# A change to a kernel

A Trainium2 kernel in raw Bass. Each change is traced through the code before it is run; then its result is given, and at the end why.

## The inputs

From the reference program:

~~~python
kernel_name = 'mk_adaln_ffn_d2_seqx_r8_5d6784'
~~~

The reference program's inputs, by name, type and shape:

~~~text
x: float32 [128, 32, 512]
cond_128: float32 [128, 128]
fside_S_0: float32 [32]
L0_cond_W0: float32 [128, 128]
L0_cond_b0: float32 [128]
L0_cond_W1: float32 [128, 128]
L0_cond_b1: float32 [128]
L0_cond_W2: float32 [128, 8]
L0_cond_b2: float32 [8]
L0_cond_weight: float32 [8, 32, 32, 1]
L0_cond_bias_k: float32 [8, 32]
L0_ffn_W_up: float32 [512, 512]
L0_ffn_gate_w: float32 [4, 512]
L0_ffn_expert_bias: float32 [4]
L0_ffn_lora_A: float32 [4, 8, 512]
L0_ffn_lora_B: float32 [4, 512, 8]
L1_cond_weight: float32 [32, 8, 9]
L1_cond_c_weight: float32 [32, 128]
L1_ffn_W_base: float32 [512, 512]
L1_ffn_b_base: float32 [512]
L1_ffn_W_gate: float32 [8, 512]
L1_ffn_A: float32 [8, 16, 512]
L1_ffn_B: float32 [8, 512, 16]
~~~

## The kernel

This version passes the check below. Parts that the changes do not touch are left out, as marked.

~~~python
from contextlib import ExitStack
import concourse.bass as bass
from concourse import mybir
ALU = mybir.AluOpType
ACT = mybir.ActivationFunctionType
AX_X = mybir.AxisListType.X
F32 = mybir.dt.float32
F32R = mybir.dt.float32r
U32 = mybir.dt.uint32
P = 128
B = 128
C = 32
H = 512
SPT = P // C
NT = B // SPT
NQ = 4
NM = H // NQ
KC = H // P
E0, R0 = 4, 8
Z0 = E0 * R0
E1, R1 = 8, 16
KATT = 8
TAPS = 9
GROUPS = 4
GC = C // GROUPS
NP = 8
NB = H // NP
PADB = NB + 1
GP = 2
CG = C // GP
WIN = 2 * NP
PADT = TAPS + 2 * (NP - 1)
HALF = H // 2
L0W = H + Z0 + E0
L1W = HALF + P + E1
# ... lines 36 to 40 left out
def adaln_ffn(nc, x, cond, fside, W0, b0, W1, b1, W2, b2, wmix, bias_k, w_up, gate_w,
# ... lines 42 to 45 left out
    mix_dram = nc.dram_tensor("agg_mix", [B, C * C], F32, kind="Internal").ap()
    with ExitStack() as ctx:
# ... lines 48 to 53 left out
        ps_mix, ps_conv, ps_turn, ps_ct = (bank(n) for n in ("ps_mix", "ps_conv", "ps_turn", "ps_ct"))
        ps_up, ps_base = bank("ps_up", 2), bank("ps_base", 2)
        cond_s, W0_s, W1_s = sb("cond_s", [P, P]), sb("W0_s", [P, P]), sb("W1_s", [P, P])
        W2_s, b0_s, b1_s = sb("W2_s", [P, KATT]), sb("b0_s", [P, 1]), sb("b1_s", [P, 1])
        b2_s, fside_s = sb("b2_s", [P, KATT]), sb("fside_s", [P, GP])
        biask_s, wctx_s = sb("biask_s", [KATT, C]), sb("wctx_s", [C, P])
        wmix_s, wconv_s = sb("wmix_s", [C, KATT, C]), sb("wconv_s", [C, GC * TAPS])
# ... lines 61 to 63 left out
        lb_raw, b1m_raw = sb("lb_raw", [P, E0, NQ, R0]), sb("b1m_raw", [P, E1, NQ, R1])
# ... lines 65 to 69 left out
        iota8, iota_e = sb("iota8", [P, E1]), sb("iota_e", [P, E0, R0])
        condT, wctxT = sb("condT", [P, P]), sb("wctxT", [P, GP, NP, CG])
# ... lines 72 to 74 left out
        att, attT = sb("att", [P, KATT]), sb("attT", [KATT, P])
        att_spread = sb("att_spread", [P, NT, KATT])
        agg_b = sb("agg_b", [P, C])
        biasT = sb("biasT", [P, GP, B])
# ... lines 79 to 82 left out
        base_hi = sb("base_hi", [P, NQ, 2, L1W], F32R)
        base_lo = sb("base_lo", [P, NQ, 2, L1W], F32R)
        lb_w, lb_tmp = sb("lb_w", [3 * Z0, H], F32R), sb("lb_tmp", [3 * Z0, H], F32R)
        b1_hi, b1_lo = sb("b1_hi", [P, H], F32R), sb("b1_lo", [P, H], F32R)
        base_p, a1_p, g1_p = sb("base_p", [P, KC, H]), sb("a1_p", [P, H]), sb("g1_p", [E1, H])
        taps = sb("taps", [C, GC, PADT])
# ... lines 89 to 93 left out
        b1m_t = sb("b1m_t", [P, NQ, E1, R1])
        xt = sb("xt", [P, 2, H])
        prod, gsum = sb("prod", [P, C, KATT]), sb("gsum", [P, C])
        mix_w = sb("mix_w", [P, SPT, C])
        wk_s, mix_b = sb("wk_s", [KATT, C * C]), sb("mix_b", [B, C, C])
# ... lines 99 to 101 left out
        y32, y_hi, y_lo = sb("y32", [P, KC, P]), sb("y_hi", [P, KC, P], F32R), sb("y_lo", [P, KC, P], F32R)
# ... lines 103 to 116 left out
        in_cond, in_mlp = sem("in_cond"), [sem(f"in_mlp{n}") for n in range(3)]
        in_mix, in_bias, in_ctx, in_conv = sem("in_mix"), sem("in_bias"), sem("in_ctx"), sem("in_conv")
        in_rows, in_b1 = sem("in_rows"), sem("in_b1")
        in_up, in_base = [sem("in_up0"), sem("in_up1")], [sem("in_base0"), sem("in_base1")]
        in_small0, in_a1, in_fside, in_gate = sem("in_small0"), sem("in_a1"), sem("in_fside"), sem("in_gate")
        x_in = [sem("x_in0"), sem("x_in1")]
        rows_out, rows_in = sem("rows_out"), [sem("rows_in0"), sem("rows_in_rest")]
        xq_in, stored = [sem("xq_in0"), sem("xq_in1")], [sem("stored0"), sem("stored1")]
        ident_zero, ident_ready, consts_ready = sem("ident_zero"), sem("ident_ready"), sem("consts_ready")
        wctx_turned, wctx_copied, table_loaded = sem("wctx_turned"), sem("wctx_copied"), sem("table_loaded")
        masks_ready, taps_zero, taps_ready = sem("masks_ready"), sem("taps_zero"), sem("taps_ready")
        cond_turned, cond_copied = sem("cond_turned"), sem("cond_copied")
        ctx_done = sem("ctx_done")
# ... lines 130 to 133 left out
        aggb_ready, ctx_ready, attb_ready = sem("aggb_ready"), sem("ctx_ready"), sem("attb_ready")
# ... lines 135 to 137 left out
        wmix_copied, lane_copied, lb_copied, b1_copied = (sem("wmix_copied"), sem("lane_copied"),
                                                          sem("lb_copied"), sem("b1_copied"))
        fill_done, fill_hi, fill_lo = sem("fill_done"), sem("fill_hi"), sem("fill_lo")
        basep_ready, a1p_ready, g1p_ready = sem("basep_ready"), sem("a1p_ready"), sem("g1p_ready")
        prod_done, gsum_done, mixw_done = sem("prod_done"), sem("gsum_done"), sem("mixw_done")
        mix_done, y32_done, yhi_done, ylo_done = sem("mix_done"), sem("y32_done"), sem("yhi_done"), sem("ylo_done")
        up_done, gate0_step, z_ready, zt_done, zT_ready = (sem("up_done"), sem("gate0_step"), sem("z_ready"),
                                                           sem("zt_done"), sem("zT_ready"))
        upgate_done, basegate_done = sem("upgate_done"), sem("basegate_done")
        in_wk, mixb_done, mixb_ready, mixb_out, mix_in = (sem("in_wk"), sem("mixb_done"), sem("mixb_ready"),
                                                          sem("mixb_out"), sem("mix_in"))
        mix_zero, xtp_done = sem("mix_zero"), sem("xtp_done")
        lb_done, x1_done, x1b_done = sem("lb_done"), sem("x1_done"), sem("x1b_done")
        xqhi_done, xqlo_done, ct_done = sem("xqhi_done"), sem("xqlo_done"), sem("ct_done")
        conv_done, c32_done, chi_done, clo_done = sem("conv_done"), sem("c32_done"), sem("chi_done"), sem("clo_done")
# ... lines 153 to 155 left out
        zhi_done, slots_ready = sem("zhi_done"), sem("slots_ready")
        ht_done, hthi_done, htlo_done = sem("ht_done"), sem("hthi_done"), sem("htlo_done")
        delta_done, out_done = sem("delta_done"), sem("out_done")
        fills = []
# ... lines 160 to 166 left out
        LB_FILL = len(fills)
        fills.append(((lb_copied, 1), [lb_rep[:, q].rearrange("m a e r -> m (a e r)")
                                        for q in range(NQ)], NQ, NM, None, None))
        for k in range(KC):
            cols = slice(k * P, (k + 1) * P)
            fills.append(((basep_ready, KC), [base_p[:, dc, cols] for dc in range(KC)], KC, P,
                          base_hi[:, k, :, 0:HALF].rearrange("m j (k d) -> m j k d", k=2),
# ... lines 174 to 192 stand in the diff
            v = bank_of[n][0:parts, 0:cnt * width].rearrange("p (k d) -> p k d", k=cnt)
            if n == LB_FILL or n < NQ:
                v = v.rearrange("p k (j m) -> p k j m", j=2)
            elif len(hi.shape) == 4:
# ... lines 197 to 200 left out
        def once(tile):
            return not isinstance(tile, int) or 0 <= tile < NT
# ... lines 203 to 232 left out
        def mix_columns(half):
            return mix_b[:, :, half * C // 2:(half + 1) * C // 2].rearrange("b i o -> b o i")
        def move_x(eng, gp, b):
            eng.dma_start(xq[:, gp, b], x1s[b * C + gp * CG:b * C + (gp + 1) * CG]).then_inc(xq_in[gp], 16)
        block = ctx.enter_context(nc.Block())
        @block.sync
        def _(sp):
            def load_x(t, par):
                sp.dma_start(xt[:, par], x_rows[bass.ds(t * P, P), :]).then_inc(x_in[par], 16)
            def load_base(half):
                k2 = slice(half * KC // 2, (half + 1) * KC // 2)
                sp.dma_start(wbase_raw[:, k2], w_base.rearrange("(k p) h -> p k h", p=P)[:, k2])\
                    .then_inc(in_base[half], 16)
# ... lines 246 to 254 stand in the diff
                sp.dma_start(wup_raw[0:NB, q2], w_up.rearrange("(m j q) h -> j m q h", j=2, q=NQ)[0, :, q2])\
                    .then_inc(in_up[half], 16)
                if half == 0:
                    load_x(0, 0)
            sp.dma_start(wctx_s[:], wctx).then_inc(in_ctx, 16)
            sp.dma_start(wk_s[:], wmix.rearrange("k o i a -> k (o i a)")).then_inc(in_wk, 16)
            load_base(0)
            sp.wait_ge(aggb_ready, 1)
            sp.dma_start(rows_dram.rearrange("(b o) -> b o", b=B), agg_b[:]).then_inc(rows_out, 16)
            load_base(1)
            sp.wait_ge(rows_out, 16)
            sp.dma_start(rows[:, 0:EARLY], rows_dram[0:EARLY].partition_broadcast(P)).then_inc(rows_in[0], 16)
            load_x(1, 1)
            sp.dma_start(g1_raw[:], w_gate).then_inc(in_gate, 16)
            sp.dma_start(ebias_s[:], ebias.partition_broadcast(P)).then_inc(in_rows, 16)
            for g in range(GP):
                sp.dma_start(fside_s[:, g:g + 1], fside.rearrange("(g o a) -> g o a", g=GP, a=1)[g].unsqueeze(0)
                             .to_broadcast([NP, CG, 1])).then_inc(in_fside, 16)
# ... lines 273 to 282 stand in the diff
                    for gp in range(GP):
                        for b in range(SPT // 2 + gp):
                            move_x(sp, gp, b)
                if isinstance(i, int) and i < REST:
# ... lines 287 to 300 stand in the diff
                if once(i - 2):
                    sp.wait_ge(out_done, (i - 1) * 2)
                    sp.dma_start(out_rows[bass.ds((i - 2) * P, P), :], ot[:, par]).then_inc(stored[par], 16)
            iterate(sp, body)
            for par in range(2):
                sp.wait_ge(stored[par], 16 * (NT // 2))
        @block.gpsimd
        def _(pool):
# ... lines 309 to 314 left out
            for j in range(2):
                pool.dma_start(lb_raw[j * NB:(j + 1) * NB].rearrange("m e q r -> m e (q r)"),
                               lora_b.rearrange("e (m j q) r -> j m e (q r)", j=2, q=NQ)[j]).then_inc(in_small0, 16)
            pool.dma_start(wconv_s[:], wconv.rearrange("o i k -> o (i k)")).then_inc(in_conv, 16)
            pool.iota(iota8[:], [[1, E1]], base=0, channel_multiplier=0,
                      allow_small_or_imprecise_dtypes=True).then_inc(consts_ready, 1)
            pool.iota(iota_e[:], [[1, E0], [0, R0]], base=0, channel_multiplier=0,
                      allow_small_or_imprecise_dtypes=True).then_inc(consts_ready, 1)
            pool.memset(x1s[:], 0.0).then_inc(consts_ready, 1)
            pool.memset(mix_all[:], 0.0).then_inc(mix_zero, 1)
            def make_prod(t):
                after(pool, gsum_done, t * 2)
                pool.tensor_tensor(prod[:], wmix_t[:], att_b[:, bass.ds(t, 1), :].to_broadcast([P, C, KATT]),
                                   ALU.mult).then_inc(prod_done, 1)
            def order_x(t, par):
                pool.tensor_copy(xtp[:, par].rearrange("p (j r m) -> p j r m", j=2, r=NQ), columns_of(xt[:, par]))\
                    .then_inc(xtp_done, 1)
            pool.wait_ge(in_small0, 64)
# ... lines 333 to 340 stand in the diff
            make_prod(1)
            pool.dma_start(b1m_raw[:].rearrange("m e q r -> m e (q r)"),
                           bb1.rearrange("e (m q) r -> m e (q r)", q=NQ)).then_inc(in_b1, 16)
            def order_rows(to, w, done):
                for half in range(2):
                    cols = slice(half * HALF, (half + 1) * HALF)
                    cp = pool.tensor_copy(to[:, cols].rearrange("d (a k m) -> d a k m", a=2, k=NQ),
# ... lines 348 to 350 left out
            for dc in range(KC // 2):
                order_rows(base_p[:, dc], wbase_raw[:, dc], basep_ready)
            pool.wait_ge(y32_done, 1)
            pool.wait_ge(yhi_done, 1)
            pool.tensor_tensor(y_lo[:], y32[:], y_hi[:], ALU.subtract).then_inc(ylo_done, 1)
# ... lines 356 to 364 stand in the diff
            pool.tensor_copy(b1m_t[:], b1m_raw[:].rearrange("m e q r -> m q e r")).then_inc(b1_copied, 1)
            def body(i, par):
                if once(i - 1):
                    for gp in range(GP):
                        pool.wait_ge(xqhi_done, 2 * i - 1 + gp)
                        pool.wait_ge(xq_in[gp], i * XQ)
                        pool.tensor_tensor(xq_lo[:, gp], xq[:, gp], xq_hi[:, gp], ALU.subtract)\
                            .then_inc(xqlo_done, 1)
                    if isinstance(i, int) and i == 1:
                        pool.wait_ge(in_rows, 32)
                    if once(i + 1):
                        pool.wait_ge(x_in[1 - par], (i + par) * 8 + 16)
                    pool.wait_ge(x1_done, 2 * i)
                    after(pool, out_done, (i - 2) * 2)
                    for j in range(2):
                        pool.tensor_tensor(columns_of(x1b[:, 1 - par])[:, j], shifted(j), columns_of(bbase_s[:])[:, j],
                                           ALU.add).then_inc(x1b_done, 1)
                if isinstance(i, int) and i + 3 < SOON:
                    make_prod(i + 3)
                if once(i + 1):
# ... lines 385 to 391 stand in the diff
            iterate(pool, body)
        @block.scalar
# ... lines 394 to 409 stand in the diff
            act.activation(ex[:, 0:1], ident[:, 0:1], ACT.Exp).then_inc(table_loaded, 1)
            def high_part(n):
                act.wait_ge(fill_done, n + 1)
                if n == LB_FILL:
                    v = fill_bank(n, 3 * Z0)
                    act.activation(lora_columns(lb_w[0:2 * Z0]), v[0:2 * Z0], ACT.Copy).then_inc(fill_hi, 1)
                    act.activation(lora_columns(lb_tmp[2 * Z0:]), v[2 * Z0:], ACT.Copy).then_inc(fill_hi, 1)
                else:
                    act.activation(fills[n][4], fill_bank(n), ACT.Copy).then_inc(fill_hi, 1)
            def x_high(i, gp):
                act.wait_ge(xq_in[gp], i * XQ)
                after(act, conv_done, 2 * i - 3 + gp)
                act.activation(xq_hi[:, gp], xq[:, gp], ACT.Copy).then_inc(xqhi_done, 1)
            def z_high(t):
                act.wait_ge(zt_done, t + 1)
                act.activation(zT[:], ps_turn[0:3 * Z0, 0, 0:P], ACT.Copy).then_inc(zhi_done, 1)
            def conv_out(t):
                act.wait_ge(conv_done, 2 * t + 1)
                after(act, ct_done, 2 * t - 1)
                for b in range(SPT):
                    cols = slice(b * NB, (b + 1) * NB)
                    act.activation(c32[:, 0, cols], ps_of[0][:, 0, cols], ACT.Identity,
                                   bias=biasT[:, 0, bass.ds(t * SPT + b, 1)]).then_inc(c32_done, 1)
            def y_high(t):
                act.wait_ge(y32_done, t + 1)
                act.activation(y_hi[:], y32[:], ACT.Copy).then_inc(yhi_done, 1)
# ... lines 436 to 438 left out
            for n in range(LB_FILL):
                high_part(n)
            y_high(0)
            high_part(LB_FILL)
            act.wait_ge(taps_ready, 1)
            act.wait_ge(masks_ready, 6)
            windows = bass.AP(taps, 0, [[GC * PADT, C], [1, WIN], [PADT, GC], [1, NP]])
            for g in range(GP):
# ... lines 447 to 459 stand in the diff
                if once(i - 1):
                    conv_out(i - 1)
                if once(i):
                    z_high(i)
                if isinstance(i, int) and i == 0:
# ... lines 465 to 470 stand in the diff
                        act.activation(chunk_major(c_hi, gp), turned(gp), ACT.Copy).then_inc(chi_done, 1)
                if once(i):
                    act.wait_ge(x1_done, 2 * (i + 1))
                    for gp in range(GP):
                        for b in range(SPT // 2 + gp, SPT):
                            move_x(act, gp, b)
# ... lines 477 to 489 stand in the diff
            dve.wait_ge(ident_ready, 1)
            dve.tensor_reduce(quad[:], ident[:].rearrange("p (j r) -> p j r", j=SPT), AX_X, ALU.add)\
                .then_inc(masks_ready, 1)
            dve.tensor_reduce(lane4[:], ident[:].rearrange("p (t j) -> p j t", j=SPT), AX_X, ALU.add)\
                .then_inc(masks_ready, 1)
            dve.tensor_reduce(tile_of[:], ident[:].rearrange("p (t j) -> p t j", j=SPT), AX_X, ALU.add)\
# ... lines 496 to 499 left out
            dve.tensor_tensor(parity_of[:], group_of[:, 0:GP], group_of[:, GP:GROUPS], ALU.add).then_inc(masks_ready, 1)
            dve.memset(gl0[:], LOWEST).then_inc(masks_ready, 1)
            dve.memset(taps[:], 0.0).then_inc(taps_zero, 1)
            def low_part(n):
                dve.wait_ge(fill_hi, n + 1 + (n >= LB_FILL))
                if n == LB_FILL:
                    dve.tensor_tensor(lora_columns(lb_w[2 * Z0:]), fill_bank(n, 3 * Z0)[2 * Z0:],
                                      lora_columns(lb_tmp[2 * Z0:]), ALU.subtract).then_inc(fill_lo, 1)
                else:
                    dve.tensor_tensor(fills[n][5], fill_bank(n), fills[n][4], ALU.subtract).then_inc(fill_lo, 1)
            def mix_sums(t, half):
# ... lines 511 to 514 left out
                dve.tensor_reduce(gsum[:, o2], prod[:, o2], AX_X, ALU.add).then_inc(gsum_done, 1)
            def mix_blocks(t, half):
                if half == 0:
                    dve.wait_ge(gsum_done, t * 2 + 2)
                    after(dve, mix_done, t)
                b2 = slice(half * SPT // 2, (half + 1) * SPT // 2)
                dve.tensor_tensor(mix_w[:, b2], gsum[:].unsqueeze(1).to_broadcast([P, SPT // 2, C]),
                                  quad[:, b2].unsqueeze(2).to_broadcast([P, SPT // 2, C]), ALU.mult)\
                    .then_inc(mixw_done, 1)
            def y_sum(t):
# ... lines 525 to 528 left out
                dve.tensor_tensor(y32[:], ps_mix[:, 0].rearrange("p (k r) -> p k r", k=KC),
                                  rows[:, bass.ds(t * P, P)].unsqueeze(1).to_broadcast([P, KC, P]),
                                  ALU.add).then_inc(y32_done, 1)
            dve.wait_ge(cond_turned, 1)
            dve.tensor_copy(condT[:], ps_mix[:, 0, 0:P]).then_inc(cond_copied, 1)
# ... lines 534 to 537 left out
            dve.tensor_copy(lane_rep[:], lane4[:].unsqueeze(2).to_broadcast([P, SPT, C])).then_inc(lane_copied, 1)
            dve.wait_ge(in_mlp[2], 32)
            dve.wait_ge(mlp_done, 3)
            dve.tensor_tensor(lg[:], ps_mix[:, 0, 0:KATT], b2_s[:], ALU.add).then_inc(att_step, 1)
# ... lines 542 to 549 left out
            dve.wait_ge(att_step, 5)
            dve.wait_ge(masks_ready, 6)
            dve.tensor_tensor(att_spread[:], tile_of[:].unsqueeze(2).to_broadcast([P, NT, KATT]),
                              att[:].unsqueeze(1).to_broadcast([P, NT, KATT]), ALU.mult)\
# ... lines 554 to 563 stand in the diff
            dve.tensor_copy(wmix_t[:], ps_ct[:, 0, 0:KATT * C].rearrange("p (k o) -> p o k", k=KATT))\
                .then_inc(wmix_ready, 1)
# ... lines 566 to 571 stand in the diff
            mix_blocks(0, 1)
            for n in range(NQ - 1):
                low_part(n)
# ... lines 575 to 591 stand in the diff
                dve.tensor_tensor(hT_lo[:], ps_turn[:, 0, 0:P], hT_hi[:], ALU.subtract).then_inc(htlo_done, 1)
            def x1_sum(t, par):
                if isinstance(t, int) and t == 0:
                    dve.wait_ge(consts_ready, 3)
                after(dve, xq_in[0], t * XQ)
                after(dve, xq_in[1], t * XQ)
                after(dve, x1b_done, 2 * t)
                dve.wait_ge(xtp_done, t + 1)
                for j in range(2):
                    dve.wait_ge(lb_done, 2 * t + j + 1)
                    dve.tensor_tensor(shifted(j), ps_up[:, j, 0:HALF].rearrange("p (r m) -> p r m", r=NQ),
                                      xtp[:, par, j * HALF:(j + 1) * HALF].rearrange("p (r m) -> p r m", r=NQ),
                                      ALU.add).then_inc(x1_done, 1)
            def z_low(t):
                dve.wait_ge(zhi_done, t + 1)
                dve.tensor_tensor(zT[Z0:2 * Z0], ps_turn[Z0:2 * Z0, 0, 0:P], zT[Z0:2 * Z0], ALU.subtract)\
                    .then_inc(zT_ready, 1)
            def conv_sum(t):
                dve.wait_ge(conv_done, 2 * t + 2)
                after(dve, ct_done, 2 * t)
                dve.tensor_tensor(c32[:, 1].rearrange("p (b m) -> p b m", b=SPT),
                                  ps_of[1][:, 0, 0:HALF].rearrange("p (b m) -> p b m", b=SPT),
                                  biasT[:, 1, bass.ds(t * SPT, SPT)].unsqueeze(2).to_broadcast([P, SPT, NB]),
                                  ALU.add).then_inc(c32b_done, 1)
            def turn_c(t, gp):
                if gp == 0:
                    after(dve, clo_done, 2 * t)
                if gp == 0:
                    dve.wait_ge(c32_done, (t + 1) * SPT)
                else:
                    dve.wait_ge(c32b_done, t + 1)
                dve.transpose(ps_ct[:, 0, gp * HALF:(gp + 1) * HALF], c32[:, gp]).then_inc(ct_done, 1)
# ... lines 624 to 632 left out
            slots = ps_base[:, 0, L1W:L1W + E1]
            def body(i, par):
                if once(i - 2):
# ... lines 636 to 650 left out
                    dve.tensor_scalar(den[:], e2[:], 1.0, None, ALU.add).then_inc(gate1_step, 1)
# ... lines 652 to 657 left out
                    dve.scalar_tensor_tensor(route[:], slots, ix1[:, 0:1], r1[:], ALU.is_equal, ALU.add)\
                        .then_inc(gate1_step, 1)
                    dve.wait_ge(gate1_step, t * G1 + 5)
                    after(dve, ht_done, t)
                    dve.scalar_tensor_tensor(
# ... lines 663 to 668 stand in the diff
                        .then_inc(gate0_step, 1)
                    dve.wait_ge(gate0_step, i * G0 + 1)
                    if soon(i + 2) and once(i - 2):
                        mix_sums(i + 2, 0)
# ... lines 673 to 682 left out
                    after(dve, zt_done, i)
                    dve.scalar_tensor_tensor(zm[:], iota_e[:].rearrange("p e r -> p (e r)").unsqueeze(1)
                                             .to_broadcast([P, 3, Z0]), ix0[:, 0:1],
                                             ps_up[:, 1, HALF:HALF + Z0].unsqueeze(1).to_broadcast([P, 3, Z0]),
# ... lines 687 to 695 stand in the diff
                if once(i):
# ... lines 697 to 706 stand in the diff
                    dve.wait_ge(chi_done, i * 2)
                    for gp in range(GP):
                        dve.tensor_tensor(chunk_major(c_lo, gp), turned(gp), chunk_major(c_hi, gp), ALU.subtract)\
                            .then_inc(clo_done, 1)
                if once(i - 2):
# ... lines 712 to 732 stand in the diff
            pe.wait_ge(ident_ready, 1)
            def fill(n):
                load, blocks, cnt, width, _, _ = fills[n]
                pe.wait_ge(*load)
                if bank_free[n]:
                    pe.wait_ge(*bank_free[n])
                for k, src in enumerate(blocks):
                    rows_in_, cols = src.shape[0], width
                    outp = 3 * Z0 if n == LB_FILL else P
                    mm = pe.transpose(bank_of[n][0:outp, k * cols:(k + 1) * cols], src,
                                      ident[0:rows_in_, 0:rows_in_])
                mm.then_inc(fill_done, 1)
            pe.wait_ge(in_cond, 16)
            pe.transpose(ps_mix[:, 0, 0:P], cond_s[:], ident[:]).then_inc(cond_turned, 1)
            pe.wait_ge(in_mlp[0], 32)
            pe.wait_ge(cond_copied, 1)
            pe.matmul(ps_mix[:, 0, 0:P], W0_s[:], condT[:], start=True, stop=True).then_inc(mlp_done, 1)
            pe.wait_ge(in_mlp[1], 32)
            pe.wait_ge(gelu_done, 1)
            pe.matmul(ps_mix[:, 0, 0:P], W1_s[:], h1T[:], start=True, stop=True).then_inc(mlp_done, 1)
            pe.wait_ge(in_mlp[2], 32)
            pe.wait_ge(gelu_done, 2)
            pe.matmul(ps_mix[:, 0, 0:KATT], h2T[:], W2_s[:], start=True, stop=True).then_inc(mlp_done, 1)
            pe.wait_ge(wmix_copied, 1)
            for k in range(KATT):
                mm = pe.transpose(ps_ct[:, 0, k * C:(k + 1) * C],
                                  wmix_rep[:, k].rearrange("o b i -> o (b i)"), ident[0:C, 0:C])
            mm.then_inc(wmix_turned, 1)
            pe.wait_ge(att_step, 5)
            pe.transpose(ps_mix[0:KATT, 0, 0:P], att[:], ident[:]).then_inc(att_turned, 1)
# ... lines 763 to 770 left out
            def up_half(t, j, cols, done, turn=None):
# ... lines 772 to 780 left out
                for k in range(KC):
                    mm = pe.matmul(into, y_lo[:, k], up_hi[:, k, cols], start=False,
                                   stop=(k == KC - 1), skip_group_check=True)
                mm.then_inc(done, 1)
            def conv(t, gp, turn=None):
# ... lines 786 to 790 left out
                for n, (rhs, w) in enumerate(((xq_hi, conv_hi), (xq_hi, conv_lo), (xq_lo, conv_hi))):
# ... lines 792 to 795 left out
                    for part in range(2):
                        mm = pe.matmul(ps_of[gp][:, 0, 0:HALF], w[:, gp, part], rhs[:, gp, :, part:part + NB],
# ... lines 798 to 812 left out
            def lora_delta(t):
                pe.wait_ge(zT_ready, t + 1)
# ... lines 815 to 817 left out
            def mix(t, par):
                pe.wait_ge(x_in[par], pair_of_x(t, par))
# ... lines 820 to 826 left out
                for k in range(KC):
                    mm = pe.matmul(ps_mix[:, 0, k * P:(k + 1) * P], xt[:, par, k * P:(k + 1) * P], weights,
                                   start=True, stop=True)
                mm.then_inc(mix_done, 1)
            def pair_of_x(t, par):
                return (t - par) * 8 + 16
            for n in range(NQ):
                fill(n)
            pe.wait_ge(aggb_ready, 1)
            mix(0, 0)
            pe.wait_ge(in_ctx, 16)
# ... lines 838 to 849 stand in the diff
                for part in range(2):
                    for p in range(NP):
                        s = part * NP + p
                        mm = pe.transpose(ps_mix[:, 0, s * C:(s + 1) * C],
                                          taps_q[:, part * NP + NP - 1 - p].rearrange("o g i q -> o (g i q)"),
                                          ident[0:C, 0:C])
                mm.then_inc(conv_turned, 1)
            pe.wait_ge(fill_lo, LB_FILL)
            def body(i, par):
                last = isinstance(i, int) and i >= NT
                if once(i):
                    pe.wait_ge(yhi_done, i + 1)
                    after(pe, x1_done, i)
                    up_half(i, 1, slice(HALF, L0W), upgate_done)
                if isinstance(i, int) and i < 2:
                    up_half(i, 0, slice(0, HALF), up_done)
# ... lines 866 to 876 stand in the diff
                    conv(i - 1, 0, turn_hw if once(i - 2) and not last else None)
                    conv(i - 1, 1)
# ... lines 879 to 889 stand in the diff
                if once(i - 2):
                    pe.wait_ge(hthi_done, i - 1)
                    for n, (lhs, w) in enumerate(((hT_hi, b1_hi), (hT_hi, b1_lo), (hT_lo, b1_hi))):
                        if n == 2:
                            pe.wait_ge(htlo_done, i - 1)
                        for j in range(2):
                            mm = pe.matmul(ps_base[:, j, 0:HALF], lhs[:], w[:, j * HALF:(j + 1) * HALF],
                                           start=False, stop=(n == 2), skip_group_check=True)
                    mm.then_inc(delta_done, 1)
# ... lines 899 to 912 stand in the diff
                        for q in range(NQ):
                            if j == 0 and q == 0:
                                pe.wait_ge(chi_done, 2 * i)
                            for w in (base_hi, base_lo):
                                pe.matmul(ps_base[:, j, 0:width], c_hi[:, q], w[:, q, j, 0:width],
                                          start=(q == 0 and w is base_hi), stop=False, skip_group_check=True)
                        if j == 0:
                            pe.wait_ge(clo_done, 2 * i)
                        for q in range(NQ):
# ... lines 922 to 927 stand in the diff
_INS = ['x', 'cond_128', 'fside_S_0', 'L0_cond_W0', 'L0_cond_b0', 'L0_cond_W1', 'L0_cond_b1', 'L0_cond_W2',
        'L0_cond_b2', 'L0_cond_weight', 'L0_cond_bias_k', 'L0_ffn_W_up', 'L0_ffn_gate_w', 'L0_ffn_expert_bias',
        'L0_ffn_lora_A', 'L0_ffn_lora_B', 'L1_cond_weight', 'L1_cond_c_weight', 'L1_ffn_W_base',
        'L1_ffn_b_base', 'L1_ffn_W_gate', 'L1_ffn_A', 'L1_ffn_B']
def kernel(**inputs):
# ... lines 933 to 938 left out
    for name in _INS:
        a = _np.ascontiguousarray(inputs[name])
        arrays[f"in_{name}"] = a
        args.append(nc.dram_tensor(f"in_{name}", a.shape, _mybir.dt.from_np(a.dtype), kind="ExternalInput").ap())
# ... lines 943 to 945 left out
~~~

## The check

Each version is built for the chip and then run in the instruction-level simulator with its race detector on. The run must end, and the outputs must be finite and agree with the reference within bounds. A version can fail by a data race, a semaphore race, a deadlock, NaN or inf, wrong values, a read of memory that it has not written, or a refusal by the build. The simulator fills memory that was never written with NaN and refuses most reads of bytes that still belong to an earlier tile. The race detector takes semaphore waits and drains, with what follows from them, as order. Queue order serves between TensorE's matmuls and transposes, except in the row-tile case below; on another engine it does not order a compute instruction's write after an earlier compute instruction's read, whatever the distance. It also counts as data races, when nothing orders them, two engines on one PSUM bank and 32-partition quadrant, reads included; two matmuls from different row tiles of one tiling mode into one bank and quadrant; and two Pool instructions in which different Q7 cores both read or both write the same 16 partitions, the cores being counted from each operand's start partition. A wait on an engine's compute instruction covers its earlier compute instructions. Most reads of SBUF or PSUM bytes last written under another tensor's name are refused, padding included.

## Change 1, to the kernel above

~~~diff
--- before.py
+++ after.py
@@ -174,19 +174,19 @@
                           base_lo[:, k, :, 0:HALF].rearrange("m j (k d) -> m j k d", k=2)))
         fills.append(((a1p_ready, 1), [a1_p[:, k * P:(k + 1) * P] for k in range(KC)], KC, P,
                       base_hi[:, :, 0, HALF:HALF + P], base_lo[:, :, 0, HALF:HALF + P]))
+        fills.append(((g1p_ready, 1), [g1_p[:, k * P:(k + 1) * P] for k in range(KC)], KC, E1,
+                      base_hi[:, :, 0, HALF + P:L1W], base_lo[:, :, 0, HALF + P:L1W]))
         fills.append(((b1_copied, 1), [b1m_t[:, q].rearrange("m e r -> m (e r)") for q in range(NQ)], NQ, NM,
                       b1_hi[:].rearrange("p (m q) -> p q m", q=NQ), b1_lo[:].rearrange("p (m q) -> p q m", q=NQ)))
-        fills.append(((g1p_ready, 1), [g1_p[:, k * P:(k + 1) * P] for k in range(KC)], KC, E1,
-                      base_hi[:, :, 0, HALF + P:L1W], base_lo[:, :, 0, HALF + P:L1W]))
         NF = len(fills)
         NF1 = LB_FILL + 1
         NF2 = NF1 + KC
         bank_of = [ps_up[:, 0], ps_up[:, 1], ps_base[:, 0], ps_base[:, 1], ps_ct[:, 0], ps_turn[:, 0],
                    ps_base[:, 0], ps_base[:, 1], ps_ct[:, 0], ps_conv[:, 0],
-                   ps_base[:, 0], ps_base[:, 1], ps_ct[:, 0]]
+                   ps_base[:, 0], ps_turn[:, 0], ps_base[:, 1]]
         bank_free = [None, None, None, None, (wmix_ready, 1), None,
                      (fill_lo, 3), (fill_lo, 4), (fill_lo, 5), (ctx_ready, 1),
-                     (fill_lo, 7), (fill_lo, 8), (fill_lo, 9)]
+                     (fill_lo, 7), (zT_ready, 1), (fill_lo, 8)]
         assert len(bank_of) == len(bank_free) == NF
         def fill_bank(n, parts=P):
             _, _, cnt, width, hi, _ = fills[n]
@@ -246,9 +246,8 @@
             sp.dma_start(cond_s[:], cond).then_inc(in_cond, 16)
             sp.dma_start(W0_s[:], W0).then_inc(in_mlp[0], 16)
             sp.dma_start(W1_s[:], W1).then_inc(in_mlp[1], 16)
+            sp.dma_start(W2_s[:], W2).then_inc(in_mlp[2], 16)
             sp.dma_start(wmix_s[:], wmix.rearrange("k o i a -> o k (i a)")).then_inc(in_mix, 16)
-            sp.dma_start(W2_s[:], W2).then_inc(in_mlp[2], 16)
-            sp.dma_start(b2_s[:], b2.partition_broadcast(P)).then_inc(in_mlp[2], 16)
             sp.dma_start(biask_s[:], bias_k).then_inc(in_bias, 16)
             for half in range(2):
                 q2 = slice(half * NQ // 2, (half + 1) * NQ // 2)
@@ -273,10 +272,13 @@
             sp.dma_start(a1_raw[:], a1.rearrange("e r d -> (e r) d")).then_inc(in_a1, 16)
             sp.dma_start(bbase_s[:], b_base.partition_broadcast(P)).then_inc(in_rows, 16)
             def body(i, par):
+                if isinstance(i, int) and i == 2:
+                    sp.wait_ge(mixb_ready, 2)
+                    sp.dma_start(mix_dram, mix_b[:].rearrange("b i o -> b (i o)")).then_inc(mixb_out, 16)
                 if once(i):
                     if not isinstance(i, int) or i + 2 < NT:
-                        if isinstance(i, int) and i == 0:
-                            sp.wait_ge(xtp_done, 1)
+                        if isinstance(i, int) and i < 2:
+                            sp.wait_ge(xtp_done, i + 1)
                         sp.wait_ge(ylo_done, i + 1)
                         load_x(i + 2, par)
                     sp.wait_ge(x1_done, 2 * (i + 1))
@@ -287,14 +289,10 @@
                     part = (B * C - EARLY) // REST
                     cols = slice(EARLY + i * part, B * C if i == REST - 1 else EARLY + (i + 1) * part)
                     sp.dma_start(rows[:, cols], rows_dram[cols].partition_broadcast(P)).then_inc(rows_in[1], 16)
-                if isinstance(i, int) and i == 1:
-                    sp.wait_ge(mixb_ready, 2)
-                    sp.dma_start(mix_dram, mix_b[:].rearrange("b i o -> b (i o)")).then_inc(mixb_out, 16)
-                if isinstance(i, int) and i in (2, 3):
-                    if i == 2:
-                        sp.wait_ge(mixb_out, 16)
-                        sp.wait_ge(mix_zero, 1)
-                    for s in range((i - 2) * SPT // 2, (i - 1) * SPT // 2):
+                if isinstance(i, int) and i == 2:
+                    sp.wait_ge(mixb_out, 16)
+                    sp.wait_ge(mix_zero, 1)
+                    for s in range(SPT):
                         rows_s = slice(s * C, (s + 1) * C)
                         sp.dma_start(mix_all[rows_s, :, rows_s],
                                      mix_dram.rearrange("(t s) (i o) -> s i t o", s=SPT, o=C)[s]).then_inc(mix_in, 16)
@@ -333,8 +331,6 @@
             for n in range(3):
                 cp = pool.tensor_copy(lb_rep[:, :, n], lb_raw[:].rearrange("m e q r -> m q e r"))
             cp.then_inc(lb_copied, 1)
-            pool.wait_ge(x_in[0], 16)
-            order_x(0, 0)
             pool.wait_ge(attb_ready, 1)
             pool.wait_ge(wmix_ready, 1)
             make_prod(0)
@@ -356,9 +352,14 @@
             pool.wait_ge(in_base[1], 16)
             for dc in range(KC // 2, KC):
                 order_rows(base_p[:, dc], wbase_raw[:, dc], basep_ready)
+            pool.wait_ge(x_in[0], 16)
+            order_x(0, 0)
             make_prod(2)
             pool.wait_ge(in_a1, 16)
             order_rows(a1_p, a1_raw, a1p_ready)
+            pool.wait_ge(y32_done, 2)
+            pool.wait_ge(yhi_done, 2)
+            pool.tensor_tensor(y_lo[:], y32[:], y_hi[:], ALU.subtract).then_inc(ylo_done, 1)
             pool.wait_ge(in_gate, 16)
             order_rows(g1_p, g1_raw, g1p_ready)
             pool.wait_ge(in_b1, 16)
@@ -385,7 +386,7 @@
                     if not once(i - 1):
                         pool.wait_ge(x_in[1 - par], 16)
                     order_x(i + 1, 1 - par)
-                if once(i + 1):
+                if once(i + 1) and once(i - 1):
                     pool.wait_ge(y32_done, i + 2)
                     pool.wait_ge(yhi_done, i + 2)
                     pool.tensor_tensor(y_lo[:], y32[:], y_hi[:], ALU.subtract).then_inc(ylo_done, 1)
@@ -394,16 +395,19 @@
         def _(act):
             act.dma_start(b0_s[:], b0.rearrange("(p a) -> p a", a=1)).then_inc(in_mlp[0], 16)
             act.dma_start(b1_s[:], b1.rearrange("(p a) -> p a", a=1)).then_inc(in_mlp[1], 16)
+            act.dma_start(b2_s[:], b2.partition_broadcast(P)).then_inc(in_mlp[2], 16)
             act.wait_ge(ident_ready, 1)
             act.activation(h1T[:, 0:1], ident[:, 0:1], ACT.Gelu).then_inc(table_loaded, 1)
-            for half in range(2):
+            def load_up(half):
                 q2 = slice(half * NQ // 2, (half + 1) * NQ // 2)
                 act.dma_start(wup_raw[NB:P, q2], w_up.rearrange("(m j q) h -> j m q h", j=2, q=NQ)[1, :, q2])\
                     .then_inc(in_up[half], 16)
+            load_up(0)
             act.wait_ge(in_mlp[0], 32)
             act.wait_ge(mlp_done, 1)
             act.wait_ge(table_loaded, 1)
             act.activation(h1T[:], ps_mix[:, 0, 0:P], ACT.Gelu, bias=b0_s[:, 0:1]).then_inc(gelu_done, 1)
+            load_up(1)
             act.wait_ge(in_mlp[1], 32)
             act.wait_ge(mlp_done, 2)
             act.activation(h2T[:], ps_mix[:, 0, 0:P], ACT.Gelu, bias=b1_s[:, 0:1]).then_inc(gelu_done, 1)
@@ -447,13 +451,23 @@
                 act.activation(taps_q[:, :, g], windows, ACT.Copy, scale=parity_of[:, g:g + 1])\
                     .then_inc(taps_ready, 1)
             def body(i, par):
+                if isinstance(i, int) and i == 1:
+                    high_part(NF2 - 1)
                 if once(i - 1):
                     x_high(i, 0)
+                if isinstance(i, int) and i == 1:
+                    high_part(NF2)
                 if once(i - 2):
                     act.wait_ge(m81_ready, i - 1)
                     act.activation(e2[:], m81[:, 0:1], ACT.Exp, bias=m81[:, 1:2], scale=-1.0).then_inc(e2_ready, 1)
                 if once(i - 1):
                     x_high(i, 1)
+                if isinstance(i, int) and i == 1:
+                    high_part(NF2 + 1)
+                if isinstance(i, int) and i == 2:
+                    act.wait_ge(mixb_done, 1)
+                    act.activation(mix_columns(0), ps_conv[:, 0].rearrange("b (o i) -> b o i", i=C), ACT.Copy)\
+                        .then_inc(mixb_ready, 1)
                 if once(i - 2):
                     act.wait_ge(ht_done, i - 1)
                     act.activation(hT_hi[:], ps_turn[:, 0, 0:P], ACT.Copy).then_inc(hthi_done, 1)
@@ -465,6 +479,8 @@
                     high_part(NF1)
                     high_part(NF1 + 1)
                     y_high(1)
+                if isinstance(i, int) and i == 1:
+                    high_part(NF2 + 2)
                 if once(i - 1):
                     act.wait_ge(ct_done, i * 2)
                     for gp in range(GP):
@@ -477,13 +493,9 @@
                 if once(i + 1) and once(i - 1):
                     y_high(i + 1)
                 if isinstance(i, int) and i == 0:
-                    for n in range(NF1 + 2, NF):
-                        high_part(n)
+                    high_part(NF1 + 2)
                     act.wait_ge(conv_turned, 1)
                     act.activation(conv_columns(conv_hi), conv_turns(), ACT.Copy).then_inc(convhi_ready, 1)
-                    act.wait_ge(mixb_done, 1)
-                    act.activation(mix_columns(0), ps_conv[:, 0].rearrange("b (o i) -> b o i", i=C), ACT.Copy)\
-                        .then_inc(mixb_ready, 1)
             iterate(act, body)
         @block.vector
         def _(dve):
@@ -554,10 +566,6 @@
                 .then_inc(spread_ready, 1)
             dve.wait_ge(att_turned, 1)
             dve.tensor_copy(attT[:], ps_mix[0:KATT, 0, 0:P]).then_inc(attT_copied, 1)
-            dve.wait_ge(in_conv, 16)
-            dve.wait_ge(taps_zero, 1)
-            dve.tensor_copy(taps[:, :, NP - 1:NP - 1 + TAPS], wconv_s[:].rearrange("o (i k) -> o i k", k=TAPS))\
-                .then_inc(taps_ready, 1)
             dve.wait_ge(aggb_done, 1)
             dve.tensor_copy(agg_b[:], ps_mix[:, 0, 0:C]).then_inc(aggb_ready, 1)
             dve.wait_ge(wmix_turned, 1)
@@ -566,6 +574,10 @@
             dve.wait_ge(attb_done, 1)
             dve.tensor_copy(att_b[:], ps_conv[:, 0, 0:NT * KATT].rearrange("p (t k) -> p t k", k=KATT))\
                 .then_inc(attb_ready, 1)
+            dve.wait_ge(in_conv, 16)
+            dve.wait_ge(taps_zero, 1)
+            dve.tensor_copy(taps[:, :, NP - 1:NP - 1 + TAPS], wconv_s[:].rearrange("o (i k) -> o i k", k=TAPS))\
+                .then_inc(taps_ready, 1)
             mix_sums(0, 0)
             mix_sums(0, 1)
             mix_blocks(0, 0)
@@ -575,17 +587,14 @@
             dve.wait_ge(rows_in[0], 16)
             y_sum(0)
             low_part(NQ - 1)
+            low_part(NQ)
             dve.wait_ge(wctx_turned, 1)
             dve.tensor_copy(wctxT[:], ps_conv[:, 0, 0:C].rearrange("p (g o) -> p g o", g=GP).unsqueeze(2)
                             .to_broadcast([P, GP, NP, CG])).then_inc(wctx_copied, 1)
-            low_part(NQ)
-            low_part(LB_FILL)
-            dve.wait_ge(ctx_done, 1)
-            dve.wait_ge(in_fside, 32)
-            dve.tensor_tensor(biasT[:], ps_conv[:, 0, 0:GP * B].rearrange("p (g b) -> p g b", g=GP),
-                              fside_s[:].unsqueeze(2).to_broadcast([P, GP, B]), ALU.add).then_inc(ctx_ready, 1)
             mix_sums(1, 0)
             mix_sums(1, 1)
+            mix_blocks(1, 0)
+            mix_blocks(1, 1)
             dve.wait_ge(in_rows, 32)
             def turned_low(t):
                 dve.wait_ge(hthi_done, t + 1)
@@ -663,6 +672,10 @@
                         hw[:], ps_base[:, 0, HALF:HALF + P].rearrange("p (e r) -> p e r", r=R1),
                         erec[:, 0:1], route[:].unsqueeze(2).to_broadcast([P, E1, R1]),
                         ALU.mult, ALU.mult).then_inc(hw_done, 1)
+                if isinstance(i, int) and i == 2:
+                    dve.wait_ge(mixb_done, 2)
+                    dve.tensor_copy(mix_columns(1), ps_mix[:, 0].rearrange("b (o i) -> b o i", i=C))\
+                        .then_inc(mixb_ready, 1)
                 if once(i):
                     dve.wait_ge(upgate_done, i + 1)
                     dve.tensor_tensor(gl0[:, 0:E0], ps_up[:, 1, HALF + Z0:HALF + Z0 + E0], ebias_s[:], ALU.add)\
@@ -687,9 +700,17 @@
                                              ALU.is_equal, ALU.mult).then_inc(z_ready, 1)
                 if once(i - 2):
                     turned_low(i - 2)
-                if isinstance(i, int) and i < 2:
-                    mix_blocks(i + 1, 0)
-                    mix_blocks(i + 1, 1)
+                if isinstance(i, int) and i == 0:
+                    low_part(LB_FILL)
+                if isinstance(i, int) and i == 1:
+                    mix_blocks(2, 0)
+                    mix_blocks(2, 1)
+                    low_part(NF2 - 1)
+                    low_part(NF2)
+                    low_part(NF2 + 1)
+                    dve.wait_ge(consts_ready, 1)
+                    dve.wait_ge(fill_lo, NF2 + 1)
+                    dve.tensor_copy(slots, iota8[:]).then_inc(slots_ready, 1)
                 if once(i - 1):
                     conv_sum(i - 1)
                     turn_c(i - 1, 0)
@@ -697,10 +718,12 @@
                     z_low(i)
                 if once(i - 1):
                     turn_c(i - 1, 1)
+                if once(i):
+                    x1_sum(i, par)
                 if isinstance(i, int) and i == 0:
                     low_part(NF1)
-                if once(i):
-                    x1_sum(i, par)
+                if isinstance(i, int) and i == 1:
+                    low_part(NF2 + 2)
                 if once(i - 2):
                     out_sum(i, par, 0)
                 if once(i - 1):
@@ -712,21 +735,20 @@
                     out_sum(i, par, 1)
                 if once(i + 1):
                     y_sum(i + 1)
+                if isinstance(i, int) and i == 0:
+                    low_part(NF1 + 1)
                 if isinstance(i, int) and i < 2:
                     mix_sums(i + 2, 0)
                     mix_sums(i + 2, 1)
                 if isinstance(i, int) and i == 0:
-                    for n in range(NF1 + 1, NF):
-                        low_part(n)
+                    dve.wait_ge(ctx_done, 1)
+                    dve.wait_ge(in_fside, 32)
+                    dve.tensor_tensor(biasT[:], ps_conv[:, 0, 0:GP * B].rearrange("p (g b) -> p g b", g=GP),
+                                      fside_s[:].unsqueeze(2).to_broadcast([P, GP, B]), ALU.add).then_inc(ctx_ready, 1)
+                    low_part(NF1 + 2)
                     dve.wait_ge(convhi_ready, 1)
                     dve.tensor_tensor(conv_columns(conv_lo), conv_turns(), conv_columns(conv_hi), ALU.subtract)\
                         .then_inc(conv_ready, 1)
-                    dve.wait_ge(mixb_done, 2)
-                    dve.tensor_copy(mix_columns(1), ps_turn[:, 0].rearrange("b (o i) -> b o i", i=C))\
-                        .then_inc(mixb_ready, 1)
-                    dve.wait_ge(consts_ready, 1)
-                    dve.wait_ge(fill_lo, NF)
-                    dve.tensor_copy(slots, iota8[:]).then_inc(slots_ready, 1)
             iterate(dve, body)
         @block.tensor
         def _(pe):
@@ -838,12 +860,13 @@
             pe.wait_ge(attb_ready, 1)
             pe.transpose(ps_conv[:, 0, 0:C], wctx_s[:], ident[0:C, 0:C]).then_inc(wctx_turned, 1)
             fill(NQ)
-            pe.wait_ge(wctx_copied, 1)
-            for gp in range(GP):
-                mm = pe.matmul(ps_conv[:, 0, gp * B:(gp + 1) * B], wctxT[:, gp].rearrange("c p o -> c (p o)"), condT[:],
-                               start=True, stop=True)
-            mm.then_inc(ctx_done, 1)
             fill(LB_FILL)
+            def make_ctx():
+                pe.wait_ge(wctx_copied, 1)
+                for gp in range(GP):
+                    mm = pe.matmul(ps_conv[:, 0, gp * B:(gp + 1) * B], wctxT[:, gp].rearrange("c p o -> c (p o)"),
+                                   condT[:], start=True, stop=True)
+                mm.then_inc(ctx_done, 1)
             def turn_taps():
                 pe.wait_ge(taps_ready, 1 + GP)
                 pe.wait_ge(y32_done, 2)
@@ -866,11 +889,13 @@
                 if isinstance(i, int) and i == 0:
                     pe.wait_ge(fill_lo, NF1)
                 if isinstance(i, int) and i == 1:
+                    for n in range(NF2 - 1, NF):
+                        fill(n)
+                    pe.wait_ge(fill_lo, NF2)
                     pe.wait_ge(conv_ready, 1)
                     pe.wait_ge(consts_ready, 3)
-                    pe.wait_ge(fill_lo, NF)
+                if isinstance(i, int) and i == 2:
                     pe.wait_ge(mixb_ready, 2)
-                    pe.wait_ge(slots_ready, 1)
                 if once(i - 1):
                     if last and once(i - 2):
                         turn_hw(i - 2)
@@ -879,11 +904,14 @@
                 elif last:
                     turn_hw(i - 2)
                 if once(i):
+                    if isinstance(i, int) and i == 1:
+                        pe.wait_ge(fill_lo, NF - 1)
                     if isinstance(i, int) and i < 2:
                         turn_z(i)
                     else:
                         up_half(i, 0, slice(0, HALF), up_done, turn_z)
                     if isinstance(i, int) and i == 0:
+                        make_ctx()
                         fill(NF1)
                         fill(NF1 + 1)
                     lora_delta(i)
@@ -899,14 +927,11 @@
                 if once(i + 1):
                     mix(i + 1, 1 - par)
                 if isinstance(i, int) and i == 0:
-                    for n in range(NF1 + 2, NF):
-                        fill(n)
+                    fill(NF1 + 2)
                     turn_taps()
-                    pe.wait_ge(in_wk, 16)
-                    pe.wait_ge(fill_lo, NF2)
-                    for half, to in enumerate((ps_conv, ps_turn)):
-                        pe.matmul(to[:, 0], attT[:], wk_s[:, half * H:(half + 1) * H], start=True, stop=True)\
-                            .then_inc(mixb_done, 1)
+                if isinstance(i, int) and i == 1:
+                    pe.wait_ge(fill_lo, NF)
+                    pe.wait_ge(slots_ready, 1)
                 if once(i - 1):
                     for j, width, done in ((0, L1W, basegate_done), (1, HALF, base_done)):
                         after(pe, out_done, (i - 2) * 2 + 1 + j)
@@ -922,6 +947,13 @@
                             mm = pe.matmul(ps_base[:, j, 0:width], c_lo[:, q], base_hi[:, q, j, 0:width],
                                            start=False, stop=(q == NQ - 1), skip_group_check=True)
                         mm.then_inc(done, 1)
+                if isinstance(i, int) and i == 1:
+                    pe.wait_ge(in_wk, 16)
+                    pe.wait_ge(c32_done, SPT)
+                    pe.wait_ge(y32_done, 3)
+                    for half, to in enumerate((ps_conv, ps_mix)):
+                        pe.matmul(to[:, 0], attT[:], wk_s[:, half * H:(half + 1) * H], start=True, stop=True)\
+                            .then_inc(mixb_done, 1)
                 if isinstance(i, int) and i == FIRST - 1:
                     pe.wait_ge(mix_in, 16 * SPT)
             iterate(pe, body)
~~~

### Trace

1. Hunks in order.
   - Fill list: g1 becomes fill 11 and b1 fill 12; `bank_of`/`bank_free` entries 11 and 12 become `ps_turn`/`(zT_ready, 1)` and `ps_base[:, 1]`/`(fill_lo, 8)`.
   - SP: W2 loads earlier and b2 moves to ACT; the `mix_dram` store goes to the top of i=2, all four `mix_all` loads to i=2, and `xtp_done` is waited for i<2.
   - Pool: `order_x(0, 0)` later; `y_lo` for t=1 leaves body 0 for the prologue.
   - ACT: `load_up` split; high parts 9 to 12 go to i=1; `mix_columns(0)` goes to i=2.
   - DVE: taps copy, low parts, `biasT`, `mix_blocks(1)`, `slots` and `mix_columns(1)` move; the last now reads `ps_mix`.
   - PE: `make_ctx` goes into i=0, fills 9 to 12 into i=1, and the mixb matmuls to the end of i=1, into `ps_conv` and `ps_mix`, with new waits.

2. Numbering. `bank_of` has 13 entries. The tail after `LB_FILL` is four base fills, a1, g1 and b1, so `LB_FILL` = 5, `NF1` = 6, `NF2` = 10, `NF` = 13. Fill 10 (a1) uses `ps_base` 0, whose earlier tenant is fill 6, and `fill_lo` 7 means low parts 0 to 6 are done. Fill 12 (b1) uses `ps_base` 1 after fill 7, and `fill_lo` 8 matches. DVE's low order is 0 to 12 in sequence, so the counts mean what they say.

3. Is fill 11 safe in `ps_turn`? Before it, `turn_z(0)` wrote the bank, read by `z_high(0)` on ACT and `z_low(0)` on DVE. `z_low` opens with `dve.wait_ge(zhi_done, t + 1)` and increments `zT_ready`, so `zT_ready` 1 covers both readers. The next writer, `turn_z(1)`, follows `pe.wait_ge(fill_lo, NF - 1)`, that is 12, so low part 11 is done, and it waited for high part 11. What `ps_of[1]` names is not printed. Both new waits fit a bank other than `ps_turn`: the PE protects `ps_turn` only before `turn_z(1)`, after the convolutions. No printed line makes it `ps_turn`.

4. `slots`: DVE writes `ps_base[:, 0, 392:400]` after `dve.wait_ge(fill_lo, NF2 + 1)`, value 11, so fill 10 in that bank has been read by both engines. Fill 12 is in the other bank. The base matmuls follow `slots_ready`. Their `start` clears bits over the bank, not data (the Trainium skill's PSUM page), and width 392 leaves the slots columns alone.

5. `ps_conv` in iterations 0 and 1. `make_ctx` waits for `wctx_copied`; `biasT` reads and increments `ctx_ready`; fill 9 waits for `ctx_ready`. `conv(0, 0)` waits for `fill_lo` 10, which covers fill 9. The mixb matmul waits for `c32_done` 4, all four `conv_out(0)` activations. `conv(1, 0)` follows `pe.wait_ge(mixb_ready, 2)` at i=2. Does DVE's `conv_sum` read `biasT` in order after DVE's own write? It waits for `conv_done` 2, whose PE predecessors waited on `ctx_ready` through fill 9, so the order exists through semaphores.

6. `ps_mix`. The second mixb matmul waits for `y32_done` 3, so `y_sum(2)` is over; `conv_sum(0)` and the tap turns precede it. `mix(3)` and the next convolution come after `mixb_ready` 2. The readers are ACT on `ps_conv` and DVE on `ps_mix`, different banks, writing disjoint halves of `mix_b`.

7. Deadlock trial, i=0. PE passes `fill_lo` 5, because low part 4 is before DVE's body. `up_half(0, ...)` needs `ylo_done` 1, early on Pool. DVE does the gate, `z_ready`, then low part 5. PE's `fill_lo` 6 then opens `turn_z(0)`. Fills 6 and 7 need `basep_ready` 4, which Pool gives before its new wait on `y32_done` 2. That wait needs `y_sum(1)`, hence `x1_sum(0)`, needing `xtp_done` 1, issued on Pool beforehand; also `mix(1)`, whose blocks are now in DVE's prologue after `gsum_done` 4, with `make_prod(1)` earlier still. `yhi_done` 2 comes from ACT's `y_high(1)` after high parts 6 and 7. DVE's `low_part(NF1)` comes before `y_sum(1)` and waits only for high part 6. `rows_in_rest` is issued by SP after `x1_done` 2. No cycle.

8. Deadlock trial, i=1. PE: up halves (`ylo_done` 2 is before g1 and b1 on Pool), fills 9 to 12, then `fill_lo` 10. ACT gives high 9, `x_high(1, 0)`, high 10, `x_high(1, 1)`, high 11, then `conv_out(0)`. DVE gives low 9 to 11 and `slots` ahead of `conv_sum(0)`. `turn_z(1)` opens at 12. ACT's high 12 follows `z_high(1)`; DVE's low 12 follows `x1_sum(1)`, which needs `lora_delta(1)`, after `turn_z(1)`. PE's `fill_lo` 13 comes after `lora_delta(1)` and `mix(2)`. It closes.

9. Deadlock trial, i=2. ACT reaches `mix_columns(0)` after `e2` (needs `m81_ready` 1, from `basegate_done` of PE i=1). DVE reaches `mix_columns(1)` after `hw`. PE waits for both only before `conv(1, 0)`. SP waits for `mixb_ready` at the top of i=2, after its i=1 moves of x; nothing those engines need before that point is issued later on SP. A middle trip such as i=5 has no new statement, except that Pool's `once(i + 1) and once(i - 1)` is true as before. In the last trips it is false, as before.

10. `y_lo` for t=1 in the Pool prologue: is PE still reading `y_lo` for t=0? `y32_done` 2 follows `x1_sum(0)` on DVE, which waited for `lb_done` 2, after the up halves on PE. Ordered. Counts: prologue t=0 and 1, body i=1 gives t=2; none is skipped or doubled.

11. `xt` reuse: `ylo_done` 2 now precedes `order_x(1, 1)`, so `load_x(3, 1)` could overwrite `xt[:, 1]` under Pool's copy. `sp.wait_ge(xtp_done, i + 1)` for i=1 asks for 2 and closes it. For i=2, `ylo_done` 3 comes after `order_x(2, 0)` on Pool, and a wait covers earlier Pool instructions. The same waits keep Pool's test of `x_in[1]` at 16 apart from the next increment.

12. Remaining items. `in_mlp[2]` still totals 32 before its waits. The taps copy stays before ACT's `taps_ready` wait. `mix_in` totals 64 as before, and the move to i=2 precedes the PE wait at `FIRST - 1`, since the earlier code used literal trips up to 3. `ps_ct` in fill 8 is read by `fill_lo` 9, before `turn_c(0, 0)` through `fill_lo` 10 and `conv_done`. g1p is ordered before b1 on Pool, matching fills 11 and 12.

13. Forecast: no fault found in the printed lines. The riskiest new access is fill 11 in `ps_turn`, closed by `(zT_ready, 1)` before and `pe.wait_ge(fill_lo, NF - 1)` after. The residue is the unprinted `ps_of` and mix waits. A pass is expected.

Verdict before the run: it passes the check (chance of passing: 80 in 100).

### Result

The version passed the check. It also gave the right result on a Trainium2 chip.

## Why change 1 passed

A near version failed with a data race:

~~~text
RaceCondition: Single-core race (core 0)
WRITE(xt) without proper synchronization with prior op READ(xt) which is Pool instruction #41, but this WRITE is only synchronized with Pool instructions through #36. The current op is SDMA packets on HWDGE queue of SP (qSPDynamicHW) engines 0,1,2,3,4,5,6,7,8,9,10,11,12,13,14,15 (#29 on engine 0).
Prior Instruction I-274 :  PL TensorCopy wait:S[x_in1]>=16 out=[dt.float32@xtp_set+512:[[1024, 128], [1, 512]]] in=[dt.float32@xt_set+512:[[1024, 128], [1, 8], [8, 64]]]  update:S[xtp_done]++1
[cut]
~~~

From that version to this one (the hunks that bear on the fault; 8 others are left out):

~~~diff
--- before.py
+++ after.py
@@ -278,6 +278,6 @@
                 if once(i):
                     if not isinstance(i, int) or i + 2 < NT:
-                        if isinstance(i, int) and i == 0:
-                            sp.wait_ge(xtp_done, 1)
+                        if isinstance(i, int) and i < 2:
+                            sp.wait_ge(xtp_done, i + 1)
                         sp.wait_ge(ylo_done, i + 1)
                         load_x(i + 2, par)
~~~

The easiest place to break is the reuse of `xt[:, 1]`. The change moves Pool's `y_lo` for t=1 ahead of `body`, so `ylo_done` reaches 2 before Pool issues `order_x(1, 1)` in trip 0. On SP in trip 1, `sp.wait_ge(ylo_done, i + 1)` asks for 2, and `load_x(3, 1)` then overwrites `xt[:, 1]`. A wait on an engine's compute instruction covers its earlier compute instructions, not its later ones, so that 2 says nothing of the later copy. SP's earlier `x1_done` 2 does not help either: `x1_sum(0)` waited for `xtp_done` 1 only.

`sp.wait_ge(xtp_done, i + 1)` under `i < 2` asks for 2, which `order_x(1, 1)` itself gives.

The near version waited on `xtp_done` only at i=0. Its message names the pair: a DMA on SP's queue writing `xt`, against Pool #41, a TensorCopy that waits for `x_in1` at 16, reads at `xt_set+512` and increments `xtp_done`. That is `order_x(1, 1)`. SP was synchronized with Pool only through #36, likely the moved subtraction.

In the kernel before the change, body 0 issued `order_x(1, 1)` before that subtraction, so `ylo_done` 2 covered it. From trip 2 that order holds again: `order_x(2, 0)` precedes `ylo_done` 3. The rule comes from the stated check.

The trace in hindsight. Step 11 decided the case: it found that `ylo_done` 2 precedes `order_x(1, 1)` and named the wait for 2 that closes it. Step 13 ranked fill 11 in `ps_turn` as the riskiest access, whereas the near version's run failed at `xt`. Step 3 rested on the unprinted `ps_of`, steps 7 and 9 partly on left-out waits, and step 12 inferred the place of `FIRST` from the earlier literal trips. The simulator pass settles that these gave no race or deadlock under the check. The separate chip run gave the right result.

To carry over. When an instruction whose semaphore also covered earlier work on its engine is moved ahead of that work, check each wait on that semaphore for the accesses it no longer covers, here the first trips of a buffer reload.
